# A change to a kernel

A Trainium2 kernel in raw Bass. Each change is traced through the code before it is run; then its result is given, and at the end why.

## The inputs

From the reference program:

~~~python
kernel_name = 'mk_gnn_resnorm_d1_gnn_r8_71a1ea'
~~~

The reference program's inputs, by name, type and shape:

~~~text
x: float32 [12500, 16]
src: int32 [400000]
dst: int32 [400000]
edge_attr_13: float32 [400000, 13]
L0_gnn_fnet_w1: float32 [13, 32]
L0_gnn_fnet_b1: float32 [32]
L0_gnn_fnet_w2: float32 [32, 256]
L0_gnn_fnet_b2: float32 [256]
L0_gnn_gru_w_ih: float32 [48, 16]
L0_gnn_gru_w_hh: float32 [48, 16]
L0_gnn_gru_b_ih: float32 [48]
L0_gnn_gru_b_hh: float32 [48]
~~~

## The kernel

This version passes the check below. Parts that the changes do not touch are left out, as marked.

~~~python
from contextlib import ExitStack
import concourse.bass as bass
from concourse import mybir
P = 128
BANK = 512
F32 = mybir.dt.float32
I32 = mybir.dt.int32
U32 = mybir.dt.uint32
ALU = mybir.AluOpType
ACT = mybir.ActivationFunctionType
AX_X = mybir.AxisListType.X
WIN = 10
SPAN = 144
XWIN = 64
TPB = 16
BPS = 4
# ... lines 17 to 22 stand in the diff
BPR = 2
GROUPS = 8
CNT = 32
SPLIT = 3
AHEAD = 2 * BPS
# ... lines 28 to 34 stand in the diff
LOOP_PAIRS = 7
GT = [max(r[k] for r in BY_PE) for k in range(HPS)]
TG = sum(GT)
SOURCES = [max(GT[k] for k in range(m, HPS, 2)) for m in range(2)]
# ... lines 39 to 44 left out
WHOLE = 3
# ... lines 46 to 50 left out
def pe_tiles(rnd, k):
    first, some = sum(BY_PE[rnd][:k]), BY_PE[rnd][k]
    return [(first + j, sum(GT[:k + 1]) - some + j, HT * (k + 1) - some + j) for j in range(some)]
def gnn_program(nc, x, x_t, src_tiles, src_pe_rows, src_pe_cols, dst_rows, dst_tiles, ef_t, w1_diag, w2_io, w2_oi,
                gates, gate_b, mix_w, out):
    N, C = x.shape
    NSUP = dst_rows.shape[0]
    SE = TPS * P
    EFR = ef_t.shape[1]
    HA = w2_oi.shape[0]
    HID = HA - 1
    WC = C * C
    CA = C + 1
    EDGE_TILES = 3125
    NBLK = NSUP * BPS
# ... lines 66 to 68 left out
    PAIRS = NSUP // 2
# ... lines 70 to 73 left out
    NS, RP, JN = 4, 98, 4
    GW = RP * JN
    GN = NS * GW
    HALF = GW // 2
# ... lines 78 to 89 left out
    def ring(rnd, i, par):
        whole = rnd * NSUP + par
        return whole % 2, i + (whole // 2 + 1)
# ... lines 93 to 95 left out
    def landed(rnd, i, par, k):
        buf, _ = ring(rnd, i, par)
# ... lines 98 to 100 left out
        first = len(pool_places(rnd, 0, k)) - usual if par == 0 else 0
        last = len(pool_places(rnd, NSUP - 1, k)) - usual if isinstance(i, int) and i == PAIRS else 0
        return i * (16 * usual) + 16 * (earlier + usual + first + last)
    def keys_use(rnd, i, par):
        buf, use = ring(rnd, i, par)
# ... lines 106 to 113 left out
    table2 = nc.dram_tensor("h_rows", [GROUPS * GN, C], F32, kind="Internal").ap()
# ... lines 115 to 120 left out
    with ExitStack() as ctx:
# ... lines 122 to 129 left out
        w2_sb = sb("w2_sb", [HA, WC])
# ... lines 131 to 137 left out
        ident = sb("ident", [P, P])
# ... lines 139 to 149 left out
        meta = sb("meta", [1, 2 * NBLK + NSUP], I32)
# ... lines 151 to 156 left out
        shared = sb("shared", [P, PICKED + SLOTS * C * AR])
# ... lines 158 to 162 left out
        agg_t = sb("agg_t", [P, 2, 2 * BPS, CNT + 1])
        slot_of = sb("slot_of", [P, NSUP * 2 * BPS])
        place = sb("place", [P, 2 * BPS, SPAN])
# ... lines 166 to 169 left out
        h_x = sb("h_x", [P, HA])
        x_x = sb("x_x", [P, C])
        rel_x = sb("rel_x", [P, 1])
        h_xt = sb("h_xt", [HA, P])
        scratch_x = fan[:, 0].rearrange("p t c n -> p (t c n)")
        prod_x = scratch_x[:, 0:C * C].rearrange("p (o i) -> p o i", o=C)
        msg_x = sb("msg_x", [P, CNT + 1])
        hot_x = scratch_x[:, C * C:C * C + XWIN]
# ... lines 178 to 223 left out
        ps_all = ps("ps_all", [P, 8 * BANK])
# ... lines 225 to 227 left out
        ps_agg = ps_all[:, 4 * BANK:5 * BANK]
        ps_own = [ps_agg[:, lo:lo + BPS * DUO * CA].rearrange("p (b w) -> p b w", b=BPS)
                  for lo in (TPB * WIN, TPB * WIN + BPS * DUO * CA)]
        ps_mix = ps_all[:, 7 * BANK:8 * BANK]
        ps_x = ps_all[:, 4 * BANK:5 * BANK]
        iota_ps = ps_all[:, 7 * BANK:7 * BANK + SPAN]
        hot = ps_all[:, 7 * BANK + SPAN:7 * BANK + SPAN + 4 * HT * WIN].rearrange(
            "p (k t n) -> p k t n", k=4, n=WIN)
        R_BANK, Z_BANK, IN_BANK0, _, TR_BANK0 = (BANK * b for b in range(5))
        side_banks = [BANK * b for b in (3, 6, 5)]
        ps_inv = ps_all[:, 6 * BANK:7 * BANK]
        I_R, I_Z, I_N, H_R, H_Z, H_N = range(6)
        def rows_of(rnd):
            return CNT + 1 if rnd == 0 else 2 * C
# ... lines 242 to 253 stand in the diff
        s_dst_nat = sem("s_dst_nat")
        s_base = sem("s_base")
        s_base_d = sem("s_base_d")
        s_base_b = sem("s_base_b")
        s_more = sem("s_more")
        s_acc = sem("s_acc")
# ... lines 260 to 271 left out
        s_xg = [[sem(f"s_xg{m}_{k}") for k in range(HPS)] for m in range(2)]
# ... lines 273 to 279 left out
        s_parts = sem("s_parts")
# ... lines 281 to 294 left out
        s_sums = sem("s_sums")
        s_mixed = sem("s_mixed")
        s_fan = sem("s_fan")
        s_p = sem("s_p")
        s_pev = sem("s_pev")
# ... lines 300 to 302 left out
        s_agg_t = sem("s_agg_t")
        s_slots = sem("s_slots")
        s_place_far = sem("s_place_far")
        s_place = sem("s_place")
        s_sc = sem("s_sc")
        s_add = sem("s_add")
        s_super = sem("s_super")
        s_end = sem("s_end")
        s_stage_x = sem("s_stage_x")
        s_turn_x = sem("s_turn_x")
        s_ht_x = sem("s_ht_x")
        s_w_x = sem("s_w_x")
        s_hot_x = sem("s_hot_x")
        s_sum_x = sem("s_sum_x")
# ... lines 317 to 346 left out
        SIDE_FROM, SIDE_EACH = 2, 2
# ... lines 348 to 373 left out
        def for_supers(eng, emit, many=1):
# ... lines 375 to 384 left out
        def is_first(i, par):
            return isinstance(i, int) and i == 0 and par == 0
        def is_last(i):
            return isinstance(i, int) and i == PAIRS
        def wait_pos(eng, s, value):
            if not (isinstance(value, int) and value <= 0):
                eng.wait_ge(s, value)
        @block.sync
        def _(sp):
# ... lines 394 to 412 left out
            for rnd in range(ROUNDS):
                def emit(i, par, rnd=rnd):
# ... lines 415 to 466 left out
                    if rnd > 0:
# ... lines 468 to 471 left out
                        if isinstance(i, int) and i == 0 and par == 1:
                            sp.wait_ge(s_parts, rnd + 1)
                        sp.dma_start(h_sb[:, buf].rearrange("p t k -> p (t k)"),
                                     h_d[bass.ds(sup, 1)].rearrange("a p w -> p (a w)")).then_inc(s_h_in[buf], 16)
# ... lines 476 to 485 left out
                if rnd == 0:
                    sp.wait_ge(s_relu, NSUP * HPS)
                    last_buf, _ = ring(0, PAIRS, 0)
                    sp.dma_start(h_d[NSUP - 1], h_sb[:, last_buf].rearrange("p t k -> p (t k)")).then_inc(s_h_out[last_buf], 16)
# ... lines 490 to 494 left out
            sp.wait_ge(s_super, ROUNDS * NSUP - 1)
# ... lines 496 to 506 left out
        def _(pool):
# ... lines 508 to 523 left out
            for rnd in range(ROUNDS):
                rows_of = x if rnd == 0 else table2
                if rnd > 0:
                    pool.wait_ge(s_table, 16 * NS * rnd)
                def emit(i, par, rnd=rnd, rows_of=rows_of):
# ... lines 529 to 531 left out
                    wait_pos(pool, s_super, rnd * NSUP + sup - 1)
                    for k in range(HPS):
                        if not (rnd == 0 and isinstance(i, int) and i == 0):
                            wait_pos(pool, s_p, (rnd * NSUP + sup) * HPS + (k - LEAD + 1))
# ... lines 536 to 548 left out
                if rnd < ROUNDS - 1:
# ... lines 550 to 553 left out
                    pool.memset(acc_all[:, GROUPS * GN:N + SPAN], 0.0).then_inc(s_zero, 1)
        @block.scalar
        def _(act):
# ... lines 557 to 562 left out
            act.dma_start(w2_sb[:], w2_oi).then_inc(s_net, 16)
            act.wait_ge(s_dst_nat, 16)
            act.dma_start(dst_sb, dst_tiles).then_inc(s_dst, 16)
            def relu(sup, buf, k):
                act.wait_ge(s_h, sup * HPS + k + 1)
                act.activation(h_sb[:, buf, k * HT:(k + 1) * HT, :].rearrange("p t k -> p (t k)"),
                               ps_h[:, 0:HT * HA], ACT.Relu).then_inc(s_relu, 1)
            def keep_products(sup, k):
                act.wait_ge(s_p, sup * HPS + k + 1)
                act.copy(pev[:, :, 2 * k:2 * k + 2, :].rearrange("p i u n -> p u i n"),
                         ps_p[k % 2][:, 0:2 * C * WIN].rearrange("p (u i n) -> p u i n", u=2, i=C)).then_inc(s_pev, 1)
            def keep_agg(sup):
                act.wait_ge(s_agg, sup + 1)
                act.copy(agg_sb[:].rearrange("p j q w -> p (j q) w")[:, :, 0:DUO * WIN],
                         ps_agg[:, 0:TPB * WIN].rearrange("p (q w) -> p q w", w=DUO * WIN)).then_inc(s_agg_sb, 1)
            def keep_turned(sup, buf):
                act.wait_ge(s_turn, sup + 1)
                act.copy(agg_t[:, buf].rearrange("p (b j) c -> p j b c", j=TSETS)[:, :, :, 0:C],
                         ps_agg[:, 0:TSETS * BPS * C].rearrange("p (j b c) -> p j b c", j=TSETS, c=C)).then_inc(
                             s_agg_t, 1)
            def src_hots(rnd, i, par, s, k):
                buf, use = ring(rnd, i, par)
                first, some = sum(GT[:k + 1]) - BY_PE[rnd][k], BY_PE[rnd][k]
# ... lines 586 to 589 left out
                else:
                    wait_pos(act, s_g, pe_count(rnd, s, 0) - (1 - k) * (0 if isinstance(s, int) and s == 1 else BY_PE[rnd][HPS - 1]))
                for kb in range(KB):
                    act.activation(src_hot[k % 2][:, kb, 0:some * P], keys[:, buf, first * P:(first + some) * P],
                                   ACT.Abs, bias=neg_key[:, kb:kb + 1]).then_inc(s_src_far, 1)
                act.wait_ge(s_src_far, KB * (HPS * (rnd * (NSUP - 1) + s - 1) + k + 1))
                hot_of = src_hot[k % 2][:, :, 0:some * P]
                act.activation(hot_of, hot_of.bitcast(F32), ACT.Relu, bias=1.0, scale=-1.0).then_inc(s_src_hot, some)
# ... lines 598 to 604 stand in the diff
            def places(sup):
                act.wait_ge(s_place_far, 2 * BPS * (sup + 1))
                act.activation(place[:], place[:], ACT.Relu, bias=1.0, scale=-1.0).then_inc(s_place, 1)
            def keep_sides(rnd, k):
                for m in range((k - SIDE_FROM) * SIDE_EACH, (k - SIDE_FROM + 1) * SIDE_EACH):
                    act.wait_ge(s_side, SIDES * rnd + m + 1)
                    act.copy(side_kept(m), ps_all[:, side_banks[m % 3]:side_banks[m % 3] + GW]).then_inc(s_side_kept, 1)
# ... lines 612 to 628 left out
            for k in range(2, 4):
                relu(0, 0, k)
# ... lines 631 to 633 left out
            act.dma_start(low_b, low_d.rearrange("r t -> (r t)").unsqueeze(0)
                          .to_broadcast([P, NBLK])).then_inc(s_base_b, 16)
            for k in range(4, HPS):
                relu(0, 0, k)
            act.wait_ge(s_key_d, 16)
            act.wait_ge(s_iota, 5)
            for rnd in range(ROUNDS):
# ... lines 641 to 668 stand in the diff
                places_far(rnd, NSUP - 1, rnd * NSUP + NSUP - 1, 1)
                places(rnd * NSUP + NSUP - 1)
                keep_agg(rnd * NSUP + NSUP - 1)
                keep_turned(rnd * NSUP + NSUP - 1, last_buf)
# ... lines 673 to 699 left out
        def _(pe):
            pe.wait_ge(s_net, 16 * NET_LOADS)
            def hidden(rnd, i, par, sup, k):
                buf, use = ring(rnd, i, par)
                if k == 0:
                    pe.wait_ge(s_ef[buf], 16 * use)
                wait_pos(pe, s_relu, sup * HPS + k)
                pe.matmul(ps_h[:, 0:HT * HA], ef[:, buf, k, :], w1_sb[:],
                          start=True, stop=True).then_inc(s_h, 1)
            def gather_rows(rnd, s, k):
                for j, (n, _, _) in enumerate(pe_tiles(rnd, k)):
# ... lines 711 to 719 left out
                    last = pe.matmul(ps_g[j], src_hot[k % 2][:, WHOLE, j * P:(j + 1) * P], tail_part,
                                     start=False, stop=True)
                    last.then_inc(s_g, 1)
            def products(sup, buf, k):
                pe.wait_ge(s_fan, sup * HPS + k + 1)
                wait_pos(pe, s_pev, sup * HPS + k - 1)
                for u in range(2):
                    for b in range(BPS):
                        last = pe.matmul(
                            ps_p[k % 2][b * HID:(b + 1) * HID, u * C * WIN:(u + 1) * C * WIN],
                            h_sb[:, buf, k * HT + u * BPS + b, 0:HID],
                            fan[:, k % 2, u * BPS + b].rearrange("p i n -> p (i n)"), start=True, stop=True)
                last.then_inc(s_p, 1)
            def own_sums(rnd, sup, buf, j):
                ca = CA if rnd == 0 else C
                pe.wait_ge(s_hot_sb, sup * (HPS // 2) + (j + 1) * STEPS_OF // 2)
                wait_pos(pe, s_sums, TSETS * sup + j)
                tiles = xg[:, buf].rearrange("p (j q u b) c -> p j b q u c", j=TSETS, q=DUOS, u=DUO)
                for b in range(BPS):
                    for q in range(DUOS):
                        last = pe.matmul(ps_own[j][q * ROW32:(q + 1) * ROW32, b, 0:DUO * ca], hot_sb[:, j, b, q, :],
                                         tiles[:, j, b, q, :, 0:ca], start=True, stop=True)
                last.then_inc(s_own, 1)
            def aggregate(sup):
                pe.wait_ge(s_pev, (sup + 1) * HPS)
                for i in range(C):
                    lo = (i % 2) * BPS * C
                    last = pe.matmul(ps_agg[lo:lo + BPS * C, 0:TPB * WIN], w2s[:, i, :],
                                     pev[:, i].rearrange("p t n -> p (t n)"), start=(i < 2), stop=(i >= C - 2))
                last.then_inc(s_agg, 1)
            def turn(sup):
                for j in range(TSETS):
# ... lines 752 to 769 stand in the diff
                for m in range((k - SIDE_FROM) * SIDE_EACH, (k - SIDE_FROM + 1) * SIDE_EACH):
                    if m == 0:
                        pe.wait_ge(s_picked, pe_total(rnd + 1))
                        pe.wait_ge(s_gru, 16 * GRU_LOADS)
                        pe.wait_ge(s_mh, 16)
                    if m >= 3:
                        pe.wait_ge(s_side_kept, SIDES * rnd + m - 2)
                    c, g = divmod(m, 3)
                    gate(side_banks[m % 3], (H_R, H_Z, H_N)[g], h_of, c).then_inc(s_side, 1)
            for k in range(HPS):
                hidden(0, 0, 0, 0, k)
            pe.wait_ge(s_ident, 1)
            tiles_x = pe.alloc_register("tiles_x")
            pe.reg_mov(tiles_x, 0)
            sums_x = pe.alloc_register("sums_x")
            pe.reg_mov(sums_x, 0)
            for rnd in range(ROUNDS):
                if rnd > 0:
                    pe.wait_ge(s_rows, NS * rnd)
                def emit(i, par, rnd=rnd):
                    s = 2 * i + par
                    sup = rnd * NSUP + s
                    buf, _ = ring(rnd, i, par)
                    if rnd == 0:
# ... lines 794 to 845 stand in the diff
                own_sums(rnd, last_sup, last_buf, 1)
# ... lines 847 to 856 stand in the diff
                def transposes(c):
                    pe.wait_ge(s_new, rnd * NS + c + 1)
                    if c >= 2:
                        pe.wait_ge(s_rows, rnd * NS + c - 1)
                    for j in range(JN):
                        col = TR_BANK0 + (c % 2) * BANK + j * P
                        nodes = h_of[:, c * GW:(c + 1) * GW].rearrange("c (p j) -> c j p", j=JN)[:, j, :]
                        last = pe.matmul(ps_all[0:RP, col:col + P], nodes,
                                         (ident if rnd < ROUNDS - 1 else center)[:], start=True, stop=True)
                    last.then_inc(s_tr, 1)
                def inverse(c):
# ... lines 868 to 871 left out
                    for u in range(2):
                        last = pe.matmul(ps_inv[:, u * HALF:(u + 1) * HALF], share[:, 2 * c + u, :], deg,
                                         start=True, stop=True)
                    last.then_inc(s_share, 1)
                def combine(c):
                    if c == 0:
                        pe.wait_ge(s_add, (rnd + 1) * NSUP * BPS)
                    else:
                        pe.wait_ge(s_pack, rnd * NS + c)
                    for u in range(2):
                        for q in range(GROUPS // 2):
                            lo = (2 * q + u) * GN + c * GW
                            last = pe.matmul(ps_mix[2 * C * q:2 * C * (q + 1), 0:GW], mix[0:acc_sum[rnd].shape[0], rnd, u, :],
                                             acc_sum[rnd][:, lo:lo + GW],
                                             start=(u == 0), stop=(u == 1))
                    last.then_inc(s_mixed, 1)
# ... lines 888 to 908 left out
        def _(dve):
# ... lines 910 to 972 left out
            def split_nodes(rnd):
# ... lines 974 to 991 left out
                dve.drain().then_inc(s_parts, 1)
# ... lines 993 to 995 left out
            def relative(lo, hi):
# ... lines 997 to 1001 left out
                near_of, more = near_tmp[:, 0:w], far_tmp[:, 0:w]
# ... lines 1003 to 1011 left out
            def columns_of_tiles():
                dve.wait_ge(s_src_col, 16)
                key_of(key_col, src_col, whole_col)
                dve.tensor_tensor(at_pe[:], src_col.bitcast(I32), key_col, ALU.subtract).then_inc(s_staged, 1)
                dve.wait_ge(s_staged, 1)
            def places_of_tiles():
                dve.wait_ge(s_meta, 16)
                dve.tensor_reduce(meta[0:1, 2 * NBLK:2 * NBLK + NSUP],
                                  meta[0:1, NBLK:2 * NBLK].rearrange("a (s b) -> a s b", b=BPS), AX_X,
                                  ALU.max).then_inc(s_more, 1)
                dve.wait_ge(s_more, 1)
                dve.wait_ge(s_slot, 16 * TQ)
                dve.wait_ge(s_lane, 16 * LANE_LOADS)
                dve.tensor_scalar(slot_of[:], slot_of[:], lane[:, 0:1], -1.0, ALU.add, ALU.mult).then_inc(s_slots, 1)
# ... lines 1026 to 1033 left out
            tiles_x = dve.alloc_register("tiles_x")
            dve.reg_mov(tiles_x, 0)
            sums_x = dve.alloc_register("sums_x")
# ... lines 1037 to 1041 left out
            def one_hots(rnd, s, d):
                wait_pos(dve, s_hot_sb, (rnd * NSUP + s) * (HPS // 2) + (d - 1))
                dve.tensor_tensor(hot_of(d), near,
                                  rel[:, bass.ds(s * TPS + 2 * d * HT, 2 * HT)].unsqueeze(2).to_broadcast(
                                      [P, 2 * HT, WIN]),
                                  ALU.is_equal).then_inc(s_hot, 1)
            def spread(rnd, i, par, sup, k):
                buf, _ = ring(rnd, i, par)
                dve.wait_ge(s_hot, sup * (HPS // 2) + k // 2 + 1)
                wait_pos(dve, s_p, sup * HPS + k - 1)
                dve.wait_ge(s_xg[buf][k], landed(rnd, i, par, k))
                if not is_first(i, par):
                    dve.wait_ge(s_xg_pe, pe_count(rnd, 2 * i + par, sum(BY_PE[rnd][:k + 1])))
                dve.tensor_tensor(fan[:, k % 2],
                                  xg[:, buf, k * HT:(k + 1) * HT, 0:C].unsqueeze(3).to_broadcast([P, HT, C, WIN]),
                                  hot[:, k % 4].unsqueeze(2).to_broadcast([P, HT, C, WIN]),
                                  ALU.mult).then_inc(s_fan, 1)
            def keep_hots(d):
                first = 2 * (d % 2)
                dve.tensor_copy(hot_sb[:, d // 2, :, first:first + 2, 0:DUO * WIN].rearrange(
                                    "p b q (u n) -> p q u b n", u=DUO),
                                hot_of(d).rearrange("p (q u b) n -> p q u b n", q=2, u=2)).then_inc(s_hot_sb, 1)
            def keep_own(rnd, sup, buf, j):
                ca = CA if rnd == 0 else C
                mine = agg_t[:, buf].rearrange("p (b j) c -> p j b c", j=TSETS)[:, j, :, C:C + ca]
                first, second = (ps_own[j][:, :, u * ca:(u + 1) * ca] for u in range(DUO))
                dve.wait_ge(s_own, TSETS * sup + j + 1)
                if j == TSETS - 1:
                    dve.wait_ge(s_agg_sb, sup + 1)
                dve.tensor_scalar(mine, first, mask[:, 0:1], None, ALU.mult).then_inc(s_own_first, 1)
                dve.wait_ge(s_own_first, TSETS * sup + j + 1)
                dve.scalar_tensor_tensor(out=mine, in0=second, scalar=mask[:, 1:2], in1=mine, op0=ALU.mult,
                                         op1=ALU.add).then_inc(s_sums, 1)
            def rows_hot(rnd, s):
                wait_pos(dve, s_picked, pe_count(rnd, s, 0))
                dve.tensor_tensor(at_hot[:], iota_ps[:, 0:AR].unsqueeze(1).to_broadcast([P, TG, AR]),
                                  at_pe[:, bass.ds(s * TG, TG)].unsqueeze(2).to_broadcast([P, TG, AR]),
                                  ALU.is_equal).then_inc(s_at_hot, 1)
            def pick_rows(rnd, s, k, js):
                for j, (n, u, _) in enumerate(pe_tiles(rnd, k)):
                    if j in js:
                        if n == 0:
                            dve.wait_ge(s_at_hot, rnd * (NSUP - 1) + s)
                        dve.wait_ge(s_g, pe_count(rnd, s, n) + 1)
                        wait_pos(dve, s_xg_pe, pe_count(rnd, s, n - j))
                        dve.tensor_tensor(picked[:, j], ps_g[j].rearrange("p (a c) -> p c a", a=AR),
                                          at_hot[:, u].unsqueeze(1).to_broadcast([P, C, AR]),
                                          ALU.mult).then_inc(s_picked, 1)
            def keep_rows(rnd, s, buf, k):
                (n, _, at), many = pe_tiles(rnd, k)[0], BY_PE[rnd][k]
# ... lines 1092 to 1102 stand in the diff
            for rnd in range(ROUNDS):
# ... lines 1104 to 1153 stand in the diff
                        if rnd == 0:
                            dve.wait_ge(s_relu, (sup + 1) * HPS)
                        else:
                            dve.wait_ge(s_h_in[buf], 16 * (i + 1))
# ... lines 1158 to 1160 left out
                        with dve.Fori(0, BPS) as b:
                            n_x = dve.value_load(meta[0:1, bass.ds(s * BPS + b + NBLK, 1)],
                                                 min_val=0, max_val=N // XWIN + 1)
                            with dve.If(n_x > 0):
                                start = dve.value_load(meta[0:1, bass.ds(s * BPS + b, 1)],
                                                       min_val=0, max_val=N)
                                with dve.Fori(0, TPB) as t:
# ... lines 1168 to 1173 left out
                                    dve.drain().then_inc(s_stage_x, 1)
                                    dve.wait_ge(s_turn_x, tiles_x)
                                    dve.tensor_copy(h_xt[:], ps_x[0:HA, 0:P])
                                    dve.drain().then_inc(s_ht_x, 1)
                                    dve.wait_ge(s_w_x, tiles_x)
# ... lines 1179 to 1182 left out
                                    dve.tensor_reduce(msg_x[:, 0:C], prod_x[:], AX_X, ALU.add)
                                    dve.drain()
                                    dve.reg_mov(start_x, start)
                                    with dve.Fori(0, n_x):
                                        dve.tensor_scalar(rel_x[:], rel_x[:], -float(XWIN), None, ALU.add)
                                        dve.drain()
                                        dve.tensor_tensor(hot_x[:], iota[:, 0:XWIN],
                                                          rel_x[:].to_broadcast([P, XWIN]), ALU.is_equal)
                                        dve.drain().then_inc(s_hot_x, 1)
                                        dve.reg_add(sums_x, sums_x, 1)
                                        dve.wait_ge(s_sum_x, sums_x)
                                        at_x = dve.snap(start_x, min_val=0, max_val=N)
                                        window = acc_all[0:rows_of(rnd), bass.ds(at_x, XWIN)]
                                        dve.tensor_tensor(window, window,
# ... lines 1197 to 1204 stand in the diff
                if rnd == ROUNDS - 1:
                    dve.wait_ge(s_xrows, 16 * 2 * NS)
                    link(dve.tensor_reduce(stat[:, 0], xrows, AX_X, ALU.add))
                    link(dve.tensor_scalar(stat[:, 0], stat[:, 0], 1.0 / C, None, ALU.mult))
                    dve.tensor_tensor(xrows, xrows, stat[:, 0].unsqueeze(3).to_broadcast([RP, GROUPS, RJ, C]),
                                      ALU.subtract)
                last, (last_buf, _) = rnd * NSUP + NSUP - 1, ring(rnd, PAIRS, 0)
# ... lines 1212 to 1224 stand in the diff
                    dve.wait_ge(s_pack, rnd * NS + c + 1)
                    dve.wait_ge(s_share, rnd * NS + c + 1)
                    dve.tensor_tensor(mean_of, mean_of, ps_inv[:, 0:GW], ALU.mult).then_inc(s_norm, 1)
                def sum_rz(c):
                    dve.wait_ge(s_gate, 2 * (rnd * NS + c) + 1)
                    dve.tensor_tensor(rz_q[:, c % 2],
                                      ps_all[:, R_BANK:R_BANK + 2 * BANK].rearrange("p (m w) -> p m w", m=2)[:, :, 0:GW],
                                      side_rz[:, :, c * GW:(c + 1) * GW], ALU.add).then_inc(s_rz_sum, 1)
                def before_n(c):
# ... lines 1234 to 1236 left out
                    link(dve.scalar_tensor_tensor(out=t, in0=of_step(side_n, c), scalar=bias[:, 5:6], in1=r,
                                                  op0=ALU.add, op1=ALU.mult))
                    dve.tensor_tensor(t, t, ps_all[:, in_bank(c):in_bank(c) + GW], ALU.add).then_inc(s_pre, 1)
                def new_h(c):
# ... lines 1241 to 1244 left out
                    dve.tensor_tensor(h, n, t, ALU.add).then_inc(s_new, 1)
                def residual(c):
                    dve.wait_ge(s_tr, rnd * NS + c + 1)
                    dve.tensor_tensor(step_rows(cent, c), step_bank(c), step_rows(xrows, c), ALU.add).then_inc(s_rows, 1)
                def deviation(c):
                    dve.wait_ge(s_sq, c + 1)
                    dve.tensor_reduce(stat[:, 0, :, c * JN:(c + 1) * JN], step_rows(rows, c), AX_X, ALU.add).then_inc(s_var, 1)
# ... lines 1252 to 1292 left out
def kernel(x, src, dst, edge_attr_13, L0_gnn_fnet_w1, L0_gnn_fnet_b1, L0_gnn_fnet_w2, L0_gnn_fnet_b2,
# ... lines 1294 to 1299 left out
    N, C = x.shape
    E, FD = edge_attr_13.shape
    HID = L0_gnn_fnet_w1.shape[1]
    HA = HID + 1
    SE = TPS * P
    NSUP = -(-E // SE)
# ... lines 1306 to 1327 left out
    for rnd, sides in enumerate(((0, SIDE), range(0, P, 2 * C))):
        for lo in sides:
# ... lines 1330 to 1357 left out
~~~

## The check

Each version is built for the chip and then run in the instruction-level simulator with its race detector on. The run must end, and the outputs must be finite and agree with the reference within bounds. A version can fail by a data race, a semaphore race, a deadlock, NaN or inf, wrong values, a read of memory that it has not written, or a refusal by the build. The simulator fills memory that was never written with NaN and refuses most reads of bytes that still belong to an earlier tile.

## Change 1, to the kernel above

~~~diff
--- before.py
+++ after.py
@@ -17,6 +17,7 @@
 TPS = TPB * BPS
 HT = BPS * 2
 HPS = TPS // HT
+VISITS = HPS // 2
 TSETS = 2
 TQ = TPB // TSETS
 STEPS_OF = HPS // TSETS
@@ -28,7 +29,7 @@
 CHUNK = 12
 LN_EPS = 1e-5
 BY_PE = ((3, 3, 3, 3, 3, 3, 3, 3), (3, 3, 3, 4, 3, 3, 3, 4))
-LEAD = 4
+LEAD = 6
 DUO = 2
 DUOS = TQ // DUO
 ROW32 = 32
@@ -242,12 +243,9 @@
         def side(rnd, b):
             lo = SIDE * (b % 2) if rnd == 0 else 2 * C * b
             return slice(lo, lo + rows_of(rnd))
-        def ps_window(rnd, b, bank=4):
-            return ps_all[side(rnd, b), bank * BANK:bank * BANK + SPAN]
-        def visits(rnd):
-            return BPS // 2 if rnd == 0 else 1
-        def scattered(rnd, s, b):
-            return (visits(0) * NSUP if rnd else 0) + s * visits(rnd) + (b // 2 + 1 if rnd == 0 else 1)
+        def ps_window(rnd, b):
+            lo = 4 * BANK + (TPB * WIN if rnd == 0 and b >= 2 else 0)
+            return ps_all[side(rnd, b), lo:lo + SPAN]
         s_net = sem("s_net")
         s_gru = sem("s_gru")
         s_dst = sem("s_dst")
@@ -598,7 +596,7 @@
             def places_far(rnd, s, sup, part):
                 if part == 0:
                     act.wait_ge(s_slots, 1)
-                    wait_pos(act, s_sc, scattered(rnd, s, 0) - 1)
+                    wait_pos(act, s_sc, sup)
                 for b in range(part * BPS, (part + 1) * BPS):
                     act.activation(place[:, b, :], iota[:], ACT.Abs,
                                    bias=slot_of[:, bass.ds(s * 2 * BPS + b, 1)]).then_inc(s_place_far, 1)
@@ -641,28 +639,35 @@
                 def emit(i, par, rnd=rnd):
                     sup = rnd * NSUP + 2 * i + par
                     buf, _ = ring(rnd, i, par)
-                    for k in range(HPS):
-                        if k == 0 and not is_last(i):
-                            src_hots(rnd, i + par, 1 - par, 2 * i + par + 1, 0)
-                        if k == 0 and not is_first(i, par):
+                    rows_next = (rnd, i + par, 1 - par, 2 * i + par + 1)
+                    for v in range(VISITS):
+                        first, second = 2 * v, 2 * v + 1
+                        if not is_last(i):
+                            if v == 0:
+                                src_hots(*rows_next, first)
+                            src_hots(*rows_next, second)
+                        keep_products(sup, first)
+                        keep_products(sup, second)
+                        if v == 0 and not is_first(i, par):
                             keep_agg(sup - 1)
-                        if k > 0 and k + 1 < HPS and not is_last(i):
-                            src_hots(rnd, i + par, 1 - par, 2 * i + par + 1, k + 1)
-                        keep_products(sup, k)
-                        if is_last(i) and k >= SIDE_FROM:
-                            keep_sides(rnd, k)
+                            places_far(rnd, 2 * i + par - 1, sup - 1, 0)
+                        if v == 1 and not is_first(i, par):
+                            keep_turned(sup - 1, 1 - buf)
+                            places(sup - 1)
                         if rnd == 0 and not is_last(i):
-                            if k == 0:
+                            if v == 0:
                                 wait_pos(act, s_h_out[1 - buf], 16 * (i + par))
-                            relu(sup + 1, 1 - buf, k)
-                        if k in (1, 2) and not is_first(i, par):
-                            places_far(rnd, 2 * i + par - 1, sup - 1, k - 1)
-                        if k == 2 and not is_first(i, par):
-                            keep_turned(sup - 1, 1 - buf)
-                        if k == 3 and not is_first(i, par):
-                            places(sup - 1)
-                        if not is_last(i) and k == 0:
-                            src_hots(rnd, i + par, 1 - par, 2 * i + par + 1, 1)
+                            relu(sup + 1, 1 - buf, first)
+                        if not is_last(i):
+                            if v + 1 < VISITS:
+                                src_hots(*rows_next, second + 1)
+                        elif v > 0:
+                            keep_sides(rnd, first)
+                            keep_sides(rnd, second)
+                        if rnd == 0 and not is_last(i):
+                            relu(sup + 1, 1 - buf, second)
+                        if v == 0 and not is_first(i, par):
+                            places_far(rnd, 2 * i + par - 1, sup - 1, 1)
                 for_supers(act, emit)
                 last_buf, _ = ring(rnd, PAIRS, 0)
                 places_far(rnd, NSUP - 1, rnd * NSUP + NSUP - 1, 0)
@@ -752,18 +757,40 @@
                     last = pe.matmul(ps_agg[:, j * BPS * C:(j + 1) * BPS * C],
                                      agg_sb[:, j].rearrange("p q w -> p (q w)"), fold[:], start=True, stop=True)
                 last.then_inc(s_turn, 1)
-            def scatter(rnd, sup, buf, pair, bank=4):
-                blocks = (2 * pair, 2 * pair + 1) if rnd == 0 else range(BPS)
-                if pair == 0:
-                    pe.wait_ge(s_agg_t, sup + 1)
-                    pe.wait_ge(s_sums, TSETS * (sup + 1))
-                    pe.wait_ge(s_place, sup + 1)
-                wait_pos(pe, s_add, sup * BPS + (2 * pair if bank == 4 else 0))
-                for j in range(2):
-                    for b in blocks:
-                        last = pe.matmul(ps_window(rnd, b, bank), agg_t[:, buf, 2 * b + j, 0:rows_of(rnd)],
-                                         place[:, 2 * b + j, :], start=(j == 0), stop=(j == 1))
+            def scatter(rnd, sup, buf):
+                pe.wait_ge(s_agg_t, sup + 1)
+                pe.wait_ge(s_sums, TSETS * (sup + 1))
+                pe.wait_ge(s_place, sup + 1)
+                wait_pos(pe, s_add, sup * BPS)
+                for pair in ((0, 1), (2, 3)) if rnd == 0 else (range(BPS),):
+                    for j in range(2):
+                        for b in pair:
+                            last = pe.matmul(ps_window(rnd, b), agg_t[:, buf, 2 * b + j, 0:rows_of(rnd)],
+                                             place[:, 2 * b + j, :], start=(j == 0), stop=(j == 1))
                 last.then_inc(s_sc, 1)
+            def general_path(rnd, i, par, s):
+                if is_first(i, par) and rnd == 0:
+                    pe.wait_ge(s_more, 1)
+                more = pe.value_load(meta[0:1, bass.ds(s + 2 * NBLK, 1)],
+                                     min_val=0, max_val=N // XWIN + 1)
+                with pe.If(more > 0):
+                    with pe.Fori(0, BPS) as b:
+                        n_x = pe.value_load(meta[0:1, bass.ds(s * BPS + b + NBLK, 1)],
+                                            min_val=0, max_val=N // XWIN + 1)
+                        with pe.If(n_x > 0):
+                            with pe.Fori(0, TPB):
+                                pe.reg_add(tiles_x, tiles_x, 1)
+                                pe.wait_ge(s_stage_x, tiles_x)
+                                pe.matmul(ps_x[0:HA, 0:P], h_x[:], ident[:],
+                                          start=True, stop=True).then_inc(s_turn_x, 1)
+                                pe.wait_ge(s_ht_x, tiles_x)
+                                pe.matmul(ps_x[:, P:P + WC], h_xt[:], w2_sb[:],
+                                          start=True, stop=True).then_inc(s_w_x, 1)
+                                with pe.Fori(0, n_x):
+                                    pe.reg_add(sums_x, sums_x, 1)
+                                    pe.wait_ge(s_hot_x, sums_x)
+                                    pe.matmul(ps_x[0:CNT + 1, P + WC:P + WC + XWIN], msg_x[:], hot_x[:],
+                                              start=True, stop=True).then_inc(s_sum_x, 1)
             def gate(bank, g, of, c):
                 return pe.matmul(ps_all[:, bank:bank + GW], gate_w[:, g, :], of_step(of, c), start=True, stop=True)
             def side_gates(rnd, k):
@@ -794,52 +821,33 @@
                         pe.wait_ge(s_relu, (sup + 1) * HPS)
                     else:
                         pe.wait_ge(s_h_in[buf], 16 * (i + 1))
-                    for k in range(HPS):
-                        products(sup, buf, k)
-                        if not is_first(i, par):
-                            if k == 0:
-                                pe.wait_ge(s_super, sup)
-                                own_sums(rnd, sup - 1, 1 - buf, 1)
-                                aggregate(sup - 1)
-                            if k == 2:
-                                pe.wait_ge(s_sums, TSETS * sup)
-                                turn(sup - 1)
-                            if k - 4 in range(visits(rnd)):
-                                scatter(rnd, sup - 1, 1 - buf, k - 4)
-                        if k == 6:
+                    for v in range(VISITS):
+                        first, second = 2 * v, 2 * v + 1
+                        products(sup, buf, first)
+                        products(sup, buf, second)
+                        if v == 0 and not is_first(i, par):
+                            pe.wait_ge(s_super, sup)
+                            own_sums(rnd, sup - 1, 1 - buf, 1)
+                            aggregate(sup - 1)
+                        if v == 1 and not is_first(i, par):
+                            pe.wait_ge(s_sums, TSETS * sup)
+                            turn(sup - 1)
+                        if v == 2 and not is_first(i, par):
+                            scatter(rnd, sup - 1, 1 - buf)
+                        if v == 3:
                             if not is_first(i, par):
                                 pe.wait_ge(s_add, sup * BPS)
                             own_sums(rnd, sup, buf, 0)
-                        if rnd == 0 and not is_last(i):
-                            hidden(rnd, i + par, 1 - par, sup + 1, k)
-                        if not is_last(i):
-                            if is_first(i, par) and k == 0:
-                                pe.wait_ge(s_parts, rnd + 1)
-                            gather_rows(rnd, s + 1, k)
-                        elif k >= SIDE_FROM:
-                            side_gates(rnd, k)
-                    if is_first(i, par) and rnd == 0:
-                        pe.wait_ge(s_more, 1)
-                    more = pe.value_load(meta[0:1, bass.ds(s + 2 * NBLK, 1)],
-                                         min_val=0, max_val=N // XWIN + 1)
-                    with pe.If(more > 0):
-                        with pe.Fori(0, BPS) as b:
-                            n_x = pe.value_load(meta[0:1, bass.ds(s * BPS + b + NBLK, 1)],
-                                                min_val=0, max_val=N // XWIN + 1)
-                            with pe.If(n_x > 0):
-                                with pe.Fori(0, TPB):
-                                    pe.reg_add(tiles_x, tiles_x, 1)
-                                    pe.wait_ge(s_stage_x, tiles_x)
-                                    pe.matmul(ps_x[0:HA, 0:P], h_x[:], ident[:],
-                                              start=True, stop=True).then_inc(s_turn_x, 1)
-                                    pe.wait_ge(s_ht_x, tiles_x)
-                                    pe.matmul(ps_x[:, P:P + WC], h_xt[:], w2_sb[:],
-                                              start=True, stop=True).then_inc(s_w_x, 1)
-                                    with pe.Fori(0, n_x):
-                                        pe.reg_add(sums_x, sums_x, 1)
-                                        pe.wait_ge(s_hot_x, sums_x)
-                                        pe.matmul(ps_x[0:CNT + 1, P + WC:P + WC + XWIN], msg_x[:], hot_x[:],
-                                                  start=True, stop=True).then_inc(s_sum_x, 1)
+                            general_path(rnd, i, par, s)
+                        if is_first(i, par) and v == 0:
+                            pe.wait_ge(s_parts, rnd + 1)
+                        for k in (first, second):
+                            if rnd == 0 and not is_last(i):
+                                hidden(rnd, i + par, 1 - par, sup + 1, k)
+                            if not is_last(i):
+                                gather_rows(rnd, s + 1, k)
+                            elif k >= SIDE_FROM:
+                                side_gates(rnd, k)
                 for_supers(pe, emit, LOOP_PAIRS)
                 last_sup, (last_buf, _) = rnd * NSUP + NSUP - 1, ring(rnd, PAIRS, 0)
                 pe.wait_ge(s_super, last_sup + 1)
@@ -847,10 +855,8 @@
                 aggregate(last_sup)
                 pe.wait_ge(s_sums, TSETS * (last_sup + 1))
                 turn(last_sup)
-                scatter(rnd, last_sup, last_buf, 0)
+                scatter(rnd, last_sup, last_buf)
                 pe.wait_ge(s_side_kept, SIDES * (rnd + 1))
-                if rnd == 0:
-                    scatter(rnd, last_sup, last_buf, 1, bank=6)
                 pe.wait_ge(s_gru, 16 * GRU_LOADS)
                 pe.wait_ge(s_relu, NSUP * HPS)
                 pe.wait_ge(s_agg_t, (rnd + 1) * NSUP)
@@ -1092,11 +1098,11 @@
                 dve.wait_ge(s_picked, pe_count(rnd, s, n) + many)
                 dve.tensor_reduce(xg[:, buf, at:at + many, 0:C], picked[:, 0:many], AX_X,
                                   ALU.add).then_inc(s_xg_pe, many)
-            def add_windows(rnd, s, sup, pair):
-                for b in (2 * pair, 2 * pair + 1):
+            def add_windows(rnd, s, sup):
+                for b in range(BPS):
                     start = dve.value_load(meta[0:1, bass.ds(s * BPS + b, 1)], min_val=0, max_val=N)
-                    if b % 2 == 0:
-                        dve.wait_ge(s_sc, scattered(rnd, s, b))
+                    if b == 0:
+                        dve.wait_ge(s_sc, sup + 1)
                     wait_pos(dve, s_add, sup * BPS + b)
                     window = acc_all[side(rnd, b), bass.ds(start, SPAN)]
                     dve.tensor_tensor(window, window, ps_window(rnd, b), ALU.add).then_inc(s_add, 1)
@@ -1104,50 +1110,10 @@
                 if rnd > 0:
                     dve.wait_ge(s_zero, (NS + 1) * rnd)
                     link(dve.tensor_copy(iota_ps, iota[:]))
-                one_hots(rnd, 0, 0)
-                def emit(i, par, rnd=rnd):
+                def general_path(i, par, rnd=rnd):
                     s = 2 * i + par
                     sup = rnd * NSUP + s
                     buf, _ = ring(rnd, i, par)
-                    for k in range(HPS):
-                        spread(rnd, i, par, sup, k)
-                        if k % 2 == 0:
-                            keep_hots(k // 2)
-                        elif k + 1 < HPS:
-                            one_hots(rnd, s, (k + 1) // 2)
-                        elif not is_last(i):
-                            one_hots(rnd, s + 1, 0)
-                        if k in (5, 6) and not is_first(i, par):
-                            add_windows(rnd, s - 1, sup - 1, k - 5)
-                        if k == 7:
-                            keep_own(rnd, sup, buf, 0)
-                        if k > 0:
-                            if not is_last(i):
-                                pick_rows(rnd, s + 1, k - 1, (0, 1))
-                        elif not is_first(i, par):
-                            pick_rows(rnd, s, HPS - 1, (0, 1))
-                        if k == 1 and not is_first(i, par):
-                            keep_own(rnd, sup - 1, 1 - buf, 1)
-                        if k > 0:
-                            if not is_last(i):
-                                pick_rows(rnd, s + 1, k - 1, (2, 3))
-                                keep_rows(rnd, s + 1, 1 - buf, k - 1)
-                        elif not is_first(i, par):
-                            pick_rows(rnd, s, HPS - 1, (2, 3))
-                            keep_rows(rnd, s, buf, HPS - 1)
-                        if is_first(i, par) and k == 0 and rnd == 0:
-                            columns_of_tiles()
-                        if not is_last(i) and k == 0:
-                            rows_hot(rnd, s + 1)
-                        if is_first(i, par) and k == 0 and rnd > 0:
-                            split_nodes(rnd)
-                        if rnd == 0 and isinstance(i, int) and i == 0:
-                            lo = AHEAD + (par * HPS + k) * CHUNK
-                            if lo < NBLK:
-                                relative(lo, min(NBLK, lo + CHUNK))
-                    if is_first(i, par) and rnd == 0:
-                        places_of_tiles()
-                        dve.wait_ge(s_acc, 32)
                     more = dve.value_load(meta[0:1, bass.ds(s + 2 * NBLK, 1)],
                                           min_val=0, max_val=N // XWIN + 1)
                     with dve.If(more > 0):
@@ -1197,8 +1163,63 @@
                                                           ps_x[0:rows_of(rnd), P + WC:P + WC + XWIN], ALU.add)
                                         dve.drain()
                                         dve.reg_add(start_x, start_x, XWIN)
-                    dve.wait_ge(s_fan, (sup + 1) * HPS)
-                    dve.nop(nofuse=True).then_inc(s_super, 1)
+                one_hots(rnd, 0, 0)
+                spread(rnd, 0, 0, rnd * NSUP, 0)
+                keep_hots(0)
+                one_hots(rnd, 0, 1)
+                if rnd == 0:
+                    columns_of_tiles()
+                else:
+                    split_nodes(rnd)
+                rows_hot(rnd, 1)
+                spread(rnd, 0, 0, rnd * NSUP, 1)
+                def emit(i, par, rnd=rnd):
+                    s = 2 * i + par
+                    sup = rnd * NSUP + s
+                    buf, _ = ring(rnd, i, par)
+                    for v in range(VISITS):
+                        first, second = 2 * v, 2 * v + 1
+                        of_fan = (rnd, i, par, sup) if v + 1 < VISITS else (rnd, i + par, 1 - par, sup + 1)
+                        spreads = v + 1 < VISITS or not is_last(i)
+                        if v + 1 == VISITS:
+                            keep_own(rnd, sup, buf, 0)
+                            if is_first(i, par) and rnd == 0:
+                                places_of_tiles()
+                                dve.wait_ge(s_acc, 32)
+                            general_path(i, par)
+                            dve.wait_ge(s_fan, (sup + 1) * HPS)
+                            dve.nop(nofuse=True).then_inc(s_super, 1)
+                        if spreads:
+                            spread(*of_fan, (first + 2) % HPS)
+                        if not is_last(i):
+                            if v == 0 and not is_first(i, par):
+                                rows_hot(rnd, s + 1)
+                            pick_rows(rnd, s + 1, first, (0,))
+                        if spreads:
+                            spread(*of_fan, (second + 2) % HPS)
+                            keep_hots((v + 1) % VISITS)
+                        if not is_last(i):
+                            pick_rows(rnd, s + 1, first, (1,))
+                        if v == 0 and not is_first(i, par):
+                            keep_own(rnd, sup - 1, 1 - buf, 1)
+                        if v == 2 and not is_first(i, par):
+                            add_windows(rnd, s - 1, sup - 1)
+                        if not is_last(i):
+                            pick_rows(rnd, s + 1, first, (2, 3))
+                            keep_rows(rnd, s + 1, 1 - buf, first)
+                            pick_rows(rnd, s + 1, second, (0,))
+                        if v + 2 < VISITS:
+                            one_hots(rnd, s, v + 2)
+                        elif not is_last(i):
+                            one_hots(rnd, s + 1, v + 2 - VISITS)
+                        if not is_last(i):
+                            pick_rows(rnd, s + 1, second, (1, 2, 3))
+                            keep_rows(rnd, s + 1, 1 - buf, second)
+                        if rnd == 0 and isinstance(i, int) and i == 0:
+                            for k in (first, second):
+                                lo = AHEAD + (par * HPS + k) * CHUNK
+                                if lo < NBLK:
+                                    relative(lo, min(NBLK, lo + CHUNK))
                 for_supers(dve, emit, LOOP_PAIRS)
                 if rnd == 0:
                     dve.wait_ge(s_h, NSUP * HPS)
@@ -1212,13 +1233,11 @@
                 keep_own(rnd, last, last_buf, 1)
                 starts = [dve.value_load(meta[0:1, (NSUP - 1) * BPS + b:(NSUP - 1) * BPS + b + 1], min_val=0,
                                          max_val=N) for b in range(BPS)]
+                dve.wait_ge(s_sc, last + 1)
                 for b in range(BPS):
-                    if b % 2 == 0:
-                        dve.wait_ge(s_sc, scattered(rnd, NSUP - 1, b))
                     wait_pos(dve, s_add, last * BPS + b)
                     window = acc_all[side(rnd, b), bass.ds(starts[b], SPAN)]
-                    dve.tensor_tensor(window, window, ps_window(rnd, b, 6 if rnd == 0 and b >= 2 else 4),
-                                      ALU.add).then_inc(s_add, 1)
+                    dve.tensor_tensor(window, window, ps_window(rnd, b), ALU.add).then_inc(s_add, 1)
                 dve.drain().then_inc(s_end, 1)
                 def mean(c):
                     mean_of = m_of[:, c * GW:(c + 1) * GW]
~~~

### Trace

1. The diff, hunk by hunk.
- `VISITS = HPS // 2` is added. TPS=64, HT=8 and HPS=8, so VISITS=4.
- `LEAD` goes from 4 to 6. It is used in the pool's `s_p` wait before it gathers into `xg`.
- `ps_window` moves blocks 2 and 3 of round 0 to bank 4, columns 160..303. `visits` and `scattered` go.
- `places_far` waits on `s_sc` at `sup`.
- The ACT loop now works two steps per visit. It touches `src_hot`, `pev`, `agg_sb`, `place` and `agg_t`.
- PE: `scatter` does all blocks with one `s_sc` increment. `general_path` becomes a function. The loop has two products per visit.
- PE tail: one scatter, and bank 6 is no longer used there.
- DVE: `add_windows` covers four blocks. `spread` runs two steps ahead, with a prologue per round. The general path moves to visit 3.
- DVE tail: one `s_sc` wait, at `last + 1`.

2. `LEAD`. Does the earlier gather overwrite rows still being read? For super G, k=0, the wait becomes s_p >= 8G-5, so product (G-1, 2) is done. The same buffer was last read by `own_sums(G-2, 1)`, which PE issues in visit 0 of G-1, before product 2. The Trainium skill (TensorE page) states that MATMULs start and complete in program order, so that read is over. For k=7 the wait is product (G, 1), two visits before spread 7 is needed. This closes.

3. `ps_window`. Bank 4 holds `ps_agg` at 0..159 and `ps_own[0]` from column 160. The window for b>=2 covers 160..303, over `ps_own[0]` and possibly the start of `ps_own[1]`. `scatter` waits `s_sums` at `TSETS * (sup + 1)`, so both `keep_own` reads are done, and `s_agg_t`, so the turned sums are out. The next `own_sums(…, 0)` waits `pe.wait_ge(s_add, sup * BPS)`, after the windows are added. No two engines share the bank unordered here.

4. `start` flags of the scatter. Blocks 0 and 1 finish j=0 and j=1 before block 2 starts on the same partitions. The skill's PSUM page says the first matmul clears only bits over the bank and written quadrants, not data, so windows 0 and 1 keep their sums. In round 1 the groups start at partition 2*C*b. With CNT=32 agreeing with 2C, each has its own quadrant. Closed.

5. `s_sc` counts. There is now one increment per super. `places_far` of super g waits s_sc >= g, and `add_windows` of super g waits g+1. At g=0 they are 0 and 1, and at the last super of round 0 they are NSUP-1 and NSUP. They match.

6. DVE lookahead. At v=3, spread k=0 of the next super waits s_p >= 8(sup+1)-1, which is product 6. Spread k=1 waits for product 7. PE issues both at the top of its visit 3, from fans written in DVE visit 2. `keep_rows` for k=0 and 1 ran in visit 0. `hot` slots: `one_hots(v+2)` replaces pair v, whose `keep_hots(v)` is covered by its `s_hot_sb` wait. `hot_sb[:, 0]` is rewritten at v=3 only after `keep_own(…, 0)` waited on `s_own`. The omitted lines of `landed` limit what can be said of its count in the loop's last trip, so nothing is concluded there.

7. General path. `scratch_x` is `fan[:, 0]`. Can it overwrite the fan of product 6? `prod_x` is written after `dve.wait_ge(s_w_x, tiles_x)`, and PE reaches that matmul after products 6 and 7. PE's `s_more` wait is met because `places_of_tiles` precedes the DVE general path in visit 3. Closed.

8. ACT order against PE, super sup >= 1, v=0. ACT issues:
`keep_products(sup, first)`
`keep_products(sup, second)`
`keep_agg(sup - 1)`
The old order was `keep_agg(sup - 1)` first, then `keep_products(sup, k)`. The question is whether the order mattered to `pev`. `keep_products` writes `pev[:, :, 2 * k:2 * k + 2, :]`. The slice carries no super or buffer index, so k=0 writes t=0,1 of the same tile each time.

9. The reader is `aggregate(sup - 1)`: it reads `pev[:, i]` over all t, 160 columns, for every i. PE's new v=0 order is `products(sup, 0)`, `products(sup, 1)`, wait `s_super`, `own_sums(sup-1, 1)`, `aggregate(sup-1)`.
Numbers for sup=1: `keep_products(1, 0)` waits only s_p >= 9, raised by the first of those products. It then writes `pev` t=0,1. `keep_products(1, 1)` waits s_p >= 10 and writes t=2,3. `aggregate(0)` waits s_pev >= 8, already met by super 0's eight copies, and comes after product 1 and `own_sums`.

10. Could another wait order them? `products(1, 1)` waits s_pev >= 8, which requires nothing of aggregate. ACT's intervening `src_hots` waits concern gathers of sup+1, whose earliest gather for this super is later on PE; for k=0 and 1 they look back to the preceding super's gathers. Neither implies `aggregate(0)` finished. `s_agg >= 1` is awaited only in `keep_agg`, now behind both writes. In the old code that wait stood ahead of the first write and was the guard. The write of `pev` for super 1 and the read for super 0 are therefore unordered. In practice ACT may write before PE reads, mixing super 1's products into super 0's sum.

11. Does a hang come earlier? Super 0, v=0: ACT makes src_hots 0 and 1, keeps products 0 and 1, relus k=0, makes src_hot 2, relus k=1. PE does products 0 and 1, hidden 0, gather 0, hidden 1, gather 1. Each wait is served by an earlier item, so the run reaches super 1. For sup>=1, `aggregate` is not blocked by the copies either. No new operand is illegal for its engine.

12. Weighing. The window, scatter, lead and DVE lookahead changes close on printed waits. The `pev` write-after-read does not, and it recurs at every super after the first in both rounds. Wrong values would be its consequence, but the race detector should meet the unordered pair first. The forecast is a data race on `pev` between ACT's `keep_products` and PE's `aggregate`.

Verdict before the run: it fails with a data race (chance of passing: 5 in 100).

### Result

The version failed with a data race.

~~~text
RaceCondition: Single-core race (core 0)
WRITE(shared) without proper synchronization with prior op READ(shared) which is PE instruction #297, but this WRITE is only synchronized with PE instructions through #272.
Prior Instruction I-3838 :  PE Matmult wait:S[s_pev]>=8 out=[dt.float32@ps_all_set+2048:[[4096, 64], [1, 160]]] in=[dt.float32@shared_set:[[4352, 128], [1, 160]], dt.float32@w2s_set:[[1024, 128], [1, 64]]] start_tensor_calc=True stop_tensor_calc=False tile_size=(128, 64) tile_position=(0, 0) 
Current Instruction I-2023 : ACT TensorCopy wait:S[s_p]>=9 out=[dt.float32@shared_set:[[4352, 128], [10, 2], [160, 16], [1, 10]]] in=[dt.float32@ps_all_set:[[4096, 128], [1, 320]]]  update:S[s_pev]++1
~~~

## Trying a fix

Steps 9 and 10 found it: ACT I-2023, waiting only `s_p` >= 9, is `keep_products(1, 0)` writing `pev` within `shared`; PE I-3838, waiting `s_pev` >= 8, is `aggregate(0)` reading it. `keep_agg(sup - 1)` must again precede both copies, since its `s_agg` wait orders that read.

~~~diff
--- before.py
+++ after.py
@@ -647,8 +647,9 @@
                                 src_hots(*rows_next, first)
                             src_hots(*rows_next, second)
+                        if v == 0 and not is_first(i, par):
+                            keep_agg(sup - 1)
                         keep_products(sup, first)
                         keep_products(sup, second)
                         if v == 0 and not is_first(i, par):
-                            keep_agg(sup - 1)
                             places_far(rnd, 2 * i + par - 1, sup - 1, 0)
                         if v == 1 and not is_first(i, par):
~~~

Waiting `s_agg` >= `sup` puts both new copies behind the whole `aggregate(sup - 1)`. No deadlock follows: before that aggregate, PE's first two products need at most `s_pev` >= `8 * sup`, met by the preceding super, and `s_super` depends on none of the delayed copies. The round tails already keep this order. The remaining risk is a second fault that the first hid, likely in lookahead or left-out aliases of `shared`. Chance of passing: 80 in 100.

The patched version passed the check.

The run confirms that the race is gone and that the outputs agree with the reference within the check's bounds; the patched version was not run on a chip. The patch cures the fault, since ACT now waits for `aggregate(sup - 1)` before it writes `pev`. It gives up the early start of the first two copies, which now also come after the `s_super` wait and `own_sums(rnd, sup - 1, 1 - buf, 1)` that precede that aggregate on PE. The hunk was tested with the rest, and no printed line shows another place to mend.

## Why change 1 failed

When a tile carries no super index and its last reader runs on another engine, the rewrite must be ordered after that reader, by a direct wait or through a chain of waits; the rule comes from the code's waits and the message. Before the change, `keep_agg(sup - 1)` gave that protection to `pev`. The last matmul of `aggregate` raises `s_agg`, and matmuls complete in program order (step 2), so `s_agg` covers all the reads.

On a chip, `aggregate(0)` could sum super 1's products: the skill's overview calls unsynced access a real hazard.

The trace in hindsight. The forecast was right, and steps 8 to 10 decided it. Step 4's separation of blocks 0 and 1 in round 0 needs `SIDE`, whose value is left out, and step 7 rests on left-out staging lines. Step 6 left the count in `landed` open for the same reason, so step 12 says too much where it has the scatter and DVE lookahead changes close on printed waits. The patched version keeps the new windows, `LEAD`, lookahead and general path, so in the simulator those doubts raised no failure; that settles nothing about a chip.

To carry over. When a software pipeline is regrouped, check for each single-buffered tile that its last reader is still ordered before the first rewrite, even where the wait that orders them sits inside a helper written for another buffer, as `s_agg` does in `keep_agg`.
